# A change to a kernel

A Trainium2 kernel in raw Bass. Each change is traced through the code before it is run; then its result is given, and at the end why.

## The inputs

From the reference program:

~~~python
kernel_name = 'mk_gps_d2_gnn_r8_e9a270'
~~~

The reference program's inputs, by name, type and shape:

~~~text
x: float32 [1250, 512]
src: int32 [21250]
dst: int32 [21250]
L0_gnn_Wl1: float32 [512, 512]
L0_gnn_bl1: float32 [512]
L0_gnn_Wr1: float32 [512, 512]
L0_gnn_Wl2: float32 [512, 512]
L0_gnn_bl2: float32 [512]
L0_gnn_Wr2: float32 [512, 512]
L0_mix_Wq: float32 [512, 512]
L0_mix_Wk: float32 [512, 512]
L0_mix_Wv: float32 [512, 512]
L0_mix_W1: float32 [512, 512]
L0_mix_W2: float32 [512, 512]
L0_ffn_Wg: float32 [512, 8]
L0_ffn_bg: float32 [8]
L0_ffn_W1: float32 [8, 512, 256]
L0_ffn_b1: float32 [8, 256]
L0_ffn_W2: float32 [8, 256, 512]
L0_ffn_b2: float32 [8, 512]
L1_gnn_W1: float32 [512, 1024]
L1_gnn_b1: float32 [1024]
L1_gnn_W2: float32 [1024, 512]
L1_gnn_b2: float32 [512]
L1_mix_W_qk: float32 [1024, 512]
L1_ffn_ln_g: float32 [512]
L1_ffn_ln_b: float32 [512]
L1_ffn_Wq: float32 [512, 512]
L1_ffn_Wk: float32 [512, 512]
L1_ffn_Wv: float32 [512, 512]
L1_ffn_Wo: float32 [512, 512]
L1_ffn_qn_g: float32 [64]
L1_ffn_kn_g: float32 [64]
L1_ffn_gate_W: float32 [512, 8]
L1_ffn_gate_b: float32 [8]
L1_ffn_W1: float32 [8, 512, 256]
L1_ffn_b1: float32 [8, 256]
L1_ffn_W2: float32 [8, 256, 512]
L1_ffn_b2: float32 [8, 512]
~~~

## The kernel

This version passes the check below. Parts that the changes do not touch are left out, as marked.

~~~python
from contextlib import ExitStack
import concourse.bass as bass
from concourse import mybir
F32 = mybir.dt.float32
F32R = mybir.dt.float32r
BF16 = mybir.dt.bfloat16
F16 = mybir.dt.float16
I32 = mybir.dt.int32
ALU = mybir.AluOpType
ACT = mybir.ActivationFunctionType
AX_X = mybir.AxisListType.X
N = 1250
D = 512
TILE = 125
NT = N // TILE
# ... lines 16 to 31 left out
def build(nc, x, src, dst, L0_gnn_Wl1, L0_gnn_bl1, L0_gnn_Wr1, L0_gnn_Wl2, L0_gnn_bl2, L0_gnn_Wr2,
# ... lines 33 to 39 left out
    with ctx:
# ... lines 41 to 61 left out
        SLOT = 20480
        S = [A0 + 50016 + SLOT * k for k in range(6)]
# ... lines 64 to 81 left out
        xnT = Pair("xnT", [128, FB, N], S[2], SLOT)
# ... lines 83 to 148 left out
        X1 = at("X1", [125, NT, D], F32, S[5])
# ... lines 150 to 160 left out
        before = at("before", [125, E, E], F32, r0 + 1664)
# ... lines 162 to 204 left out
        xn2 = Pair("xn2", [125, NT, D], S[4], lo_at=S[0])
# ... lines 206 to 269 left out
        ln_var, ln_std, ln_xnf, ln_hi = sem("ln_var"), sem("ln_std"), sem("ln_xnf"), sem("ln_hi")
# ... lines 271 to 303 left out
        k_min, k_exped, k_hi, k_ready, k_used = (sem(n) for n in ("k_min", "k_exped", "k_hi", "k_ready", "k_used"))
# ... lines 305 to 390 left out
        lnno = {(s, i): NT * s + i for s in range(3) for i in range(NT)}
        lnno |= {(3 + s, i): 3 * NT + 2 * i + s for s in range(2) for i in range(NT)}
# ... lines 393 to 560 left out
        def _(sp):
# ... lines 562 to 578 left out
            for i in range(2, NT):
                sp.wait_ge(ln_xnf, i - 1)
# ... lines 581 to 683 left out
            for i in range(NT):
                r, n = out_no[("xn", i)]
                sp.wait_ge(ln_xnf, lnno[(1, i)] + 1)
# ... lines 687 to 713 left out
            for i in range(NT):
                r, n = out_no[("xm0", i)]
                sp.wait_ge(x2_done, i + 1)
                sp.dma_start(xdv[i], X1[:, i, :]).then_inc(x_out[r], 16)
# ... lines 718 to 742 left out
            stream("xa3", "xq", xev, xfv, xg, lambda i: sp.wait_ge(x3_sum, i + 1),
                   lambda i: sp.wait_ge(ln_xnf, lnno[(3, i)] + 1))
# ... lines 745 to 770 left out
        def _(pool):
# ... lines 772 to 888 left out
            for i in range(NT):
                completed(pool, ("xt", 2, i))
                pool.wait_ge(ln_hi, NT + i + 1)
                pool.tensor_tensor(xn2.lo[:, i, :], xn2.lo32[:, i, :], xn2.hi32[:, i, :], ALU.subtract)\
# ... lines 893 to 898 left out
            for i in range(NT):
                pool.tensor_tensor(xn2.lo32[:, i, :], xn2.hi32[:, i, :], xn2.lo[:, i, :].bitcast(F32), ALU.add)\
# ... lines 901 to 975 left out
        def _(act):
            def hi(key, dst_, src_):
                completed(act, key)
                act_his.append(key)
                act.activation(dst_, src_, ACT.Copy).then_inc(hi_done, 1)
            def ln_sqrt(s, i):
                n = lnno[(s, i)]
# ... lines 983 to 985 left out
            def ln_T_hi(s, i, T):
                key = ("xt", s, i)
                hi(key, T.hi[:, :, i * TILE:(i + 1) * TILE],
                   bank(key)[:, 0:FB * TILE].rearrange("p (b n) -> p b n", b=FB))
            def work_hi(key):
# ... lines 991 to 993 left out
                elif key[0] == "mi":
                    b = key[1]
                    act.wait_ge(mi_sum, b + 1)
                    act.activation(MI.hi[:, b, :], MI.lo32[:, b, :], ACT.Copy).then_inc(mi_hi, 1)
# ... lines 998 to 1000 left out
            for i in range(NT + 1):
                if i + 1 < NT:
                    ln_sqrt(0, i + 1)
                if i < NT:
                    act.wait_ge(ln_xnf, i + 1)
                    act.activation(xn.hi[:, i, :], xnf[i % 2][:], ACT.Copy).then_inc(ln_hi, 1)
                if i >= 1:
                    ln_T_hi(0, i - 1, xnT)
# ... lines 1009 to 1021 left out
            def context_hi(b):
                carried(act, ("cx", b))
                act.activation(ctxp.hi[:, b, :], cxt[:], ACT.Copy).then_inc(cx_hi, 1)
            k_exp(0)
            for b in range(FB):
# ... lines 1027 to 1042 left out
                drain(act.activation(c1f[:], bank(("c1", b)), ACT.Copy), ("c1", b))
# ... lines 1044 to 1053 left out
            for i in range(NT):
                if i + 1 < NT:
                    q_exp(i + 1)
                for key in torch_after(i):
# ... lines 1058 to 1062 left out
                    drain(act.activation(wout[n % 2][:, ib, :], bank(key), ACT.Copy), key)
# ... lines 1064 to 1067 left out
            act.activation(AT[:, 0:4, :], zero[0:TILE, 0:1].broadcast_to((TILE, 4 * N))
                           .rearrange("p (j n) -> p j n", j=4), ACT.Copy).then_inc(at_zero, 1)
# ... lines 1070 to 1102 left out
            def pair_high():
                act.wait_ge(wr1_in, 16)
                act.activation(WB.hi[:], WB.lo32[:], ACT.Copy).then_inc(pair_hi, 1)
# ... lines 1106 to 1122 left out
                    beside_out(key)
            act.wait_ge(deg_ready, 1)
            act.activation(dinc[:], dinc[:], ACT.Sqrt).then_inc(deg_root, 1)
            act.wait_ge(ones_ready, 1)
            act.wait_ge(moe_placed, 16)
            act.wait_ge(still_by_act, SETS - len(BY_DVE))
            n = 0
            for f in range(FB):
                for c, (o, w) in enumerate(CH):
                    n += 1
                    act.wait_ge(a1_sum, n)
                    act.activation(hT.hi[:, f, o:o + w], hT.lo32[:, f, o:o + w], ACT.Relu).then_inc(a1_hi, 1)
            act.wait_ge(deg_ready, 2)
            act.activation(CNTB[:], CNTB[:], ACT.Sqrt).then_inc(deg_root, 1)
            for i in range(NT):
                hi(("y2", i), y.hi[:, i, :], bank(("y2", i))[0:TILE, :])
            ln_sqrt(1, 0)
            for i in range(NT):
                if i + 1 < NT:
                    ln_sqrt(1, i + 1)
                key = ("xt", 1, i)
                completed(act, key)
                if i >= 2:
                    act.wait_ge(lg_tiles, i - 1)
                drain(act.activation(xT1[i % 2][:], bank(key)[:, 0:FB * TILE].rearrange("p (b n) -> p b n", b=FB),
                                     ACT.Copy), key)
            def gate_exp(s):
                act.wait_ge(lg_less, s + 1)
                act.activation(ex[s][:], lgt[s][:], ACT.Exp).then_inc(lg_exp, 1)
            def acc_starts(s):
                for c, (o, w) in enumerate(CH):
                    hi(("gt", s, c), gT[s].hi[:, o:o + w], bank(("gt", s, c))[0:E, 0:w])
                for i in range(NT):
                    key = ("ac", s, i)
                    completed(act, key)
                    drain(act.activation(acc[:, i, :], bank(key)[0:TILE, :], ACT.Copy), key)
            def hidden(s, e, e_, later, func):
                act.wait_ge(bias_placed, e_ + 1)
                for f in range(2):
                    if f == 1 and e == 0:
                        gate_exp(s)
                    for c, (o, w) in enumerate(CH):
                        key = ("hd", s, e, f, c)
                        completed(act, key, later)
                        b_ = BIAS + 2 * (e % 2) + f
                        drain(act.activation(hE[e % 2].lo32[:, f, o:o + w], bank(key)[:, 0:w], func,
                                             bias=cols[:, b_:b_ + 1]), key)
            def hiddens(s, func):
                hidden(s, 0, 0, 0, func)
                acc_starts(s)
                with act.Fori(0, PAIRS) as k:
                    hidden(s, 1, k * 2 + 1, k * 4, func)
                    hidden(s, 2, k * 2 + 2, k * 4, func)
                hidden(s, 7, 7, 0, func)
            gate_exp(0)
            for n in range(SLOTS + 3):
                if n < SLOTS:
                    key = ("xA", n)
                    completed(act, key)
                    if n >= 2:
                        completed(act, ("xB", n - 2))
                    drain(act.activation(xsT[n % 2][:], bank(key).rearrange("p (b n) -> p b n", b=FB), ACT.Copy), key)
                if 0 <= n - 2 < SLOTS:
                    m = n - 2
                    key = ("xC", m)
                    completed(act, key)
                    if m >= 2:
                        completed(act, ("xD", m - 2))
                    drain(act.activation(hidT[m % 2][:], bank(key)[:, 0:HID].rearrange("p (f n) -> p f n", f=2),
                                         ACT.Relu), key)
            act.wait_ge(unit_in[1], unit_no["Wqk1"][1])
            completed(act, ("xD", SLOTS - 1))
            for b in range(FB):
                act.activation(WB.hi[:, b, :], rawq1[:, b, :], ACT.Copy).then_inc(pair_hi, 1)
            def k_high(i):
                carried(act, ("k2", i))
                if i >= 2:
                    act.wait_ge(k_used, i - 1)
                act.activation(kp[i % 2].hi[:], kx[i % 2][:], ACT.Copy).then_inc(k_hi, 1)
            ln_sqrt(2, 0)
# ... lines 1203 to 1216 stand in the diff
                x_stored(act, ("xm0", i))
            for b in range(FB):
                hi(("kv", b), kv.hi[:, b, :], bank(("kv", b)))
            hi(("ks",), ksum.hi[:], bank(("ks",))[:, 0:2 * FB].rearrange("p (b a) -> p b a", b=FB))
            def q_exps(g, f):
                act.wait_ge(q_min, g * FB + f + 1)
                q_ = q2[g % 2].lo32[:, f, :]
                act.activation(q_, q_, ACT.Exp).then_inc(q_exped, 1)
            def q_his(g, f):
                carried(act, ("q2", g, f))
                act.activation(q2[g % 2].hi[:, f, :], q2[g % 2].lo32[:, f, :], ACT.Copy).then_inc(q_hi, 1)
            for g in range(NQ):
                for f in range(FB + 1):
                    if f < FB:
                        q_exps(g, f)
                    if f > 0:
                        q_his(g, f - 1)
                for i in (2 * g, 2 * g + 1):
                    act.wait_ge(xs_scaled, i + 1)
                    act.activation(xn2.hi[:, i, :], xn2.lo32[:, i, :], ACT.Copy).then_inc(xs_hi, 1)
            for n, (f, c) in enumerate(HX):
                o, w = CH[c]
                carried(act, ("z", f, c))
                act.activation(zT.hi[:, f, o:o + w], zT.lo32[:, f, o:o + w], ACT.Copy).then_inc(z_hi, 1)
            x_stored(act, ("xq", NT - 2))
            x_stored(act, ("xq", NT - 1))
            for hf in range(2):
                for f, c in HX:
                    o, w = CH[c]
                    key = ("h1", hf, f, c)
                    completed(act, key)
                    b_ = COL["gb1"] + FB * hf + f
                    drain(act.activation(h1T.lo32[:, f, o:o + w], bank(key)[:, 0:w], ACT.Relu,
                                         bias=ccol[:, b_:b_ + 1]), key)
                    carried(act, key)
                    act.activation(h1T.hi[:, f, o:o + w], h1T.lo32[:, f, o:o + w], ACT.Copy).then_inc(h1_hi, 1)
                for i in range(NT):
                    key = ("yy", hf, i)
                    if hf == 0:
                        completed(act, key)
                        drain(act.activation(y3.lo32[:, i, :], bank(key)[0:TILE, :], ACT.Copy,
                                             scale=dinc[:, i:i + 1]), key)
                    else:
                        carried(act, key)
                        act.activation(y3.hi[:, i, :], y3.lo32[:, i, :], ACT.Copy).then_inc(y3_hi, 1)
            def gained(i):
                key = ("xt", 4, i)
                completed(act, key)
                sl = slice(i * TILE, (i + 1) * TILE)
                for b in range(FB):
                    g_, b_ = COL["ln_g"] + b, COL["ln_b"] + b
                    ins = act.activation(hxT.lo32[:, b, sl], bank(key)[:, b * TILE:(b + 1) * TILE], ACT.Identity,
                                         bias=ccol[:, b_:b_ + 1], scale=ccol[:, g_:g_ + 1])
                drain(ins, key)
                carried(act, key)
                act.activation(hxT.hi[:, :, sl], hxT.lo32[:, :, sl], ACT.Copy).then_inc(hx_hi, 1)
            def v_out(i):
                completed(act, ("pv", i))
                drain(act.activation(V32[:, i, :], bank(("pv", i))[0:TILE, :], ACT.Copy), ("pv", i))
            for i in range(NT):
                ln_sqrt(3, i)
                ln_sqrt(4, i)
                if i >= 2:
                    gained(i - 2)
                if i >= 3:
                    v_out(i - 3)
            gained(NT - 2)
            v_out(NT - 3)
            gained(NT - 1)
            v_out(NT - 2)
            v_out(NT - 1)
            def squares(s, w, i):
                completed(act, ("p" + w, i))
                if i >= 2 or s:
                    act.wait_ge(unit_sum, NT * s + i - 1)
                act.activation(sqr[i % 2][:], bank(("p" + w, i))[0:TILE, :], ACT.Square).then_inc(squared, 1)
            def roots(s, i):
                c = 8 * (i % 2)
                act.wait_ge(unit_sum, NT * s + i + 1)
                act.activation(cols[0:TILE, 16 + c:24 + c], cols[0:TILE, c:c + 8], ACT.Sqrt).then_inc(unit_root, 1)
# ... lines 1297 to 1304 left out
            for n, (s, w, i) in enumerate(UNIT_TILES):
# ... lines 1306 to 1313 left out
                act.activation(dst_[up, even, sl], t_[up], ACT.Copy, scale=g_[up])
                act_his.append(key)
                act.activation(dst_[down, odd, sl], t_[down], ACT.Copy, scale=g_[down]).then_inc(hi_done, 1)
                if n + 2 < len(UNIT_TILES):
                    roots(UNIT_TILES[n + 2][0], UNIT_TILES[n + 2][2])
                if w == "k":
                    act.wait_ge(hi_done, len(act_his))
                    act.activation(KA[down, even, sl], KA32[up, even, sl], ACT.Copy)
                    act.activation(KA[up, odd, sl], KA32[down, odd, sl], ACT.Copy).then_inc(k_twice, 1)
# ... lines 1323 to 1328 left out
            def sums(n):
# ... lines 1330 to 1335 left out
                act.activation(SUM[up, 0:w], bank(("ov", b, c, 0))[down, 0:w], ACT.Copy)
                act.activation(SUM[down, 0:w], bank(("ov", b, c, 1))[up, 0:w], ACT.Copy).then_inc(sums_out, 1)
            def out_hi(n):
# ... lines 1339 to 1342 left out
                act.activation(OT[:, b, 0, o:o + w], OT32[:, b, 1, o:o + w], ACT.Copy).then_inc(ot_hi, 1)
            def tops(n):
# ... lines 1345 to 1351 left out
                act.activation(QX[n % 2][DH:DH + 1, 0, 0:w], bank(key)[0:1, 0:w], ACT.Copy)
                drain(act.activation(QX[n % 2][0:1, 1, 0:w], bank(key)[32:33, 0:w], ACT.Copy), key)
# ... lines 1354 to 1374 left out
        def _(dve):
# ... lines 1376 to 1386 left out
            def ln_stats(s, i, x_):
                n = lnno[(s, i)]
                st = LNS[n % 2]
                if n >= 2:
                    dve.wait_ge(ln_xnf, n - 1)
# ... lines 1392 to 1394 left out
            def ln_norm(s, i, x_, xnf_):
                n = lnno[(s, i)]
                st = LNS[n % 2]
                dve.wait_ge(ln_std, n + 1)
                link(dve.reciprocal(st[:, 10:11], st[:, 9:10]))
                dve.tensor_scalar(xnf_, x_, st[:, 6:7], st[:, 10:11], ALU.subtract, ALU.mult).then_inc(ln_xnf, 1)
            def ln_T_lo(s, i, T):
                key = ("xt", s, i)
                sl = slice(i * TILE, (i + 1) * TILE)
                lo(key, T.lo[:, :, sl], bank(key)[:, 0:FB * TILE].rearrange("p (b n) -> p b n", b=FB), T.hi32[:, :, sl])
# ... lines 1405 to 1426 left out
            for i in range(NT + 1):
# ... lines 1428 to 1430 left out
                if i < NT:
# ... lines 1432 to 1434 left out
                    ln_norm(0, i, xt_[i % 2][:], xnf[i % 2][:])
                    dve.wait_ge(ln_hi, i + 1)
                    dve.tensor_tensor(xn.lo[:, i, :], xnf[i % 2][:], xn.hi32[:, i, :], ALU.subtract)\
                        .then_inc(ln_lo, 1)
                if i >= 1:
                    ln_T_lo(0, i - 1, xnT)
# ... lines 1441 to 1665 left out
            def a2_x(i):
# ... lines 1667 to 1670 left out
                drain(dve.scalar_tensor_tensor(out=X1[:, i, :], in0=bank(("a2", i))[0:TILE, :],
# ... lines 1672 to 1674 left out
                ln_stats(1, i, X1[:, i, :])
            a2_x(0)
            for i in range(NT):
                ln_norm(1, i, X1[:, i, :], xnS[:, i, :])
# ... lines 1679 to 1763 left out
            link(dve.tensor_tensor(filledE[:], spread(total, (E, NT), 2), spread(posF[:, 0:NT], (E, NT), 1), ALU.is_gt))
            link(dve.tensor_reduce(count[:, 1, :], filledE[:], AX_X, ALU.add))
            link(dve.tensor_tensor(before[:], lower[:], spread(count[:, 1, :], (E, E), 1), ALU.mult))
            link(dve.tensor_reduce(count[:, 2, :], before[:], AX_X, ALU.add))
            link(dve.tensor_scalar(count[:, 3, :], count[:, 2, :], 128.0, None, ALU.mult))
            drain(dve.tensor_tensor(ranked[:], inner.rearrange("p (t e) -> p t e", t=NT),
                                    spread(count[:, 3, :], (NT, E), 1), ALU.add), key)
            carried(dve, key)
            link(dve.tensor_tensor(ranked[:], ranked[:], cumA[:, PAD:PAD + NT, :], ALU.add))
            link(dve.tensor_tensor(ranked[:], ranked[:], hot[:], ALU.mult))
            link(dve.tensor_reduce(posF[:, 0:NT], ranked[:], AX_X, ALU.add))
            link(dve.tensor_scalar(ownerF[:, 0:SLOTS - 1], levels[:, 1:SLOTS], 128.0, None, ALU.mult))
            link(dve.tensor_tensor(over16[:], spread(posF[:, 0:NT], (NT, SLOTS - 1), 2),
                                   spread(ownerF[:, 0:SLOTS - 1], (NT, SLOTS - 1), 1), ALU.is_ge))
            link(dve.tensor_reduce(posF[:, 10:10 + NT], over16[:], AX_X, ALU.add))
            link(dve.scalar_tensor_tensor(out=posF[:, 20:20 + NT], in0=posF[:, 10:10 + NT], scalar=-128.0,
                                          in1=posF[:, 0:NT], op0=ALU.mult, op1=ALU.add))
            link(dve.tensor_tensor(slotM[:], spread(posF[:, 10:10 + NT], (NT, SLOTS), 2),
                                   spread(levels[:, 0:SLOTS], (NT, SLOTS), 1), ALU.is_equal))
            link(dve.tensor_tensor(slotM[:], slotM[:], spread(ids[:], (NT, SLOTS), 2), ALU.mult))
            dve.tensor_tensor(hotR[:], spread(posF[:, 20:20 + NT], (NT, 128), 2), spread(iotaR[:], (NT, 128), 1),
                              ALU.is_equal).then_inc(routed, 1)
            link(dve.tensor_tensor(owner[:], spread(levels[:, 0:SLOTS], (SLOTS, E - 1), 2),
                                   spread(count[:, 2, 1:E], (SLOTS, E - 1), 1), ALU.is_ge))
            link(dve.tensor_reduce(ownerF[:, 0:SLOTS], owner[:], AX_X, ALU.add))
            link(dve.tensor_copy(slotE[0:1, 0:SLOTS], ownerF[0:1, 0:SLOTS]))
            link(dve.tensor_copy(pos[:], posF[:, 0:NT]))
            key = ("iv",)
            completed(dve, key)
            drain(dve.tensor_scalar(idxF[:], bank(key)[:, 0:SLOTS], float(N), None, ALU.add), key)
            carried(dve, key)
            dve.tensor_copy(idx[:], idxF[:]).then_inc(routed, 1)
            softmax_scale(0)
            with dve.If(fit == 1):
                for j in range(NT):
                    sl = slice(j * TILE, (j + 1) * TILE)
                    ins = dve.tensor_tensor(AT[:, j, sl], AT[:, j, sl].bitcast(F32), ident[0:TILE, 0:TILE], ALU.add)
                ins.then_inc(self_loops, 1)
            with dve.Else():
                for j in range(NT):
                    sl = slice(j * TILE, (j + 1) * TILE)
                    ins = dve.tensor_tensor(AT32[:, j, sl], AT32[:, j, sl], ident[0:TILE, 0:TILE], ALU.add)
                ins.then_inc(self_loops, 1)
            dve.wait_ge(routed, 3)
            dve.wait_ge(moe_placed, 16 * (1 + 2 * E + 2))
            for n in range(SLOTS + 3):
                if 0 <= n - 1 < SLOTS:
                    m = n - 1
                    e = dve.value_load(slotE[0:1, m:m + 1], min_val=0, max_val=E - 1)
                    key = ("xB", m)
                    completed(dve, key)
                    if m >= 2:
                        completed(dve, ("xC", m - 2))
                    drain(dve.tensor_tensor(hid[m % 2][:], bank(key)[:, 0:HID],
                                            B1all[:, bass.ds(e, 1), :].rearrange("p a n -> p (a n)"), ALU.add), key)
                if 0 <= n - 3 < SLOTS:
                    m = n - 3
                    e = dve.value_load(slotE[0:1, m:m + 1], min_val=0, max_val=E - 1)
                    key = ("xD", m)
                    completed(dve, key)
                    if m >= NXS:
                        dve.wait_ge(ys_out[m % NXS], 16 * (m // NXS))
                    drain(dve.tensor_tensor(ysl[m % NXS][:], bank(key),
                                            B2all[:, bass.ds(e, 1), :].rearrange("p a n -> p (a n)"), ALU.add), key)
            def last_added(s, i):
                key = ("eo", s, 7, i)
                dve.wait_ge(x2_sum, i + 1)
                completed(dve, key)
                drain(dve.scalar_tensor_tensor(out=X3[:, i, :], in0=bank(key)[0:TILE, :], scalar=gate[:, i, 7:8],
                                               in1=X3[:, i, :], op0=ALU.mult, op1=ALU.add), key)
            def row_landed(t):
                dve.wait_ge(rows_in[t % NXS], 16 * (len(range(t % NXS, SLOTS, NXS)) + t // NXS + 1))
            def x2_(i):
                row_landed(i)
                dve.scalar_tensor_tensor(out=X1[:, i, :], in0=yg[i % NXS][:], scalar=gred[0][:, 2, i:i + 1],
                                         in1=X1[:, i, :], op0=ALU.mult, op1=ALU.add).then_inc(x2_done, 1)
                dve.wait_ge(x2_done, i + 1)
                ln_stats(2, i, X1[:, i, :])
            for b in range(FB):
                dve.wait_ge(pair_hi, b + 2)
# ... lines 1844 to 1849 stand in the diff
                drain(dve.scalar_tensor_tensor(out=kx[i % 2][:], in0=bank(("k2", i))[0:TILE, :], scalar=0.0,
                                               in1=kx[i % 2][:], op0=ALU.max, op1=ALU.add), ("k2", i))
            def k_low(i):
                dve.wait_ge(k_hi, i + 1)
# ... lines 1854 to 1869 stand in the diff
            completed(dve, key)
            drain(dve.tensor_copy(ksrow[:], bank(key)[0:2, :]), key)
            for b in range(FB):
                lo(("kv", b), kv.lo[:, b, :], bank(("kv", b)), kv.hi32[:, b, :])
            lo(("ks",), ksum.lo[:], bank(("ks",))[:, 0:2 * FB].rearrange("p (b a) -> p b a", b=FB), ksum.hi32[:])
            def q_mins(g, f):
                completed(dve, ("q2", g, f))
                dve.tensor_scalar(q2[g % 2].lo32[:, f, :], bank(("q2", g, f))[:, 0:QC], 0.0, None, ALU.min)\
                    .then_inc(q_min, 1)
            def q_sums(g, f):
                q_ = q2[g % 2].lo32[:, f, :]
                dve.wait_ge(q_exped, g * FB + f + 1)
                drain(dve.scalar_tensor_tensor(out=q_, in0=bank(("q2", g, f))[:, 0:QC], scalar=0.0, in1=q_,
                                               op0=ALU.max, op1=ALU.add), ("q2", g, f))
            def q_los(g, f):
                q_ = q2[g % 2]
                dve.wait_ge(q_hi, g * FB + f + 1)
                dve.tensor_tensor(q_.lo[:, f, :], q_.lo32[:, f, :], q_.hi32[:, f, :], ALU.subtract).then_inc(q_ready, 1)
            def mixed(i):
                c = 24 + 2 * (i % 2)
                completed(dve, ("dn", i))
                drain(dve.tensor_scalar(cols[0:TILE, c:c + 1], bank(("dn", i))[0:TILE, 0:1], 1e-6, None, ALU.add),
                      ("dn", i))
                carried(dve, ("dn", i))
                link(dve.reciprocal(cols[0:TILE, c + 1:c + 2], cols[0:TILE, c:c + 1]))
                x_landed(dve, ("xq", i))
                completed(dve, ("mx", i))
                drain(dve.scalar_tensor_tensor(out=xq[i % 2][:], in0=bank(("mx", i))[0:TILE, :],
                                               scalar=cols[0:TILE, c + 1:c + 2], in1=xq[i % 2][:],
                                               op0=ALU.mult, op1=ALU.add), ("mx", i))
            for g in range(NQ + 1):
                if g < NQ:
                    if g >= 2:
                        completed(dve, ("mx", 2 * g - 3))
                    for f in range(FB + 2):
                        if f < FB:
                            q_mins(g, f)
                        if 0 < f <= FB:
                            q_sums(g, f - 1)
                        if f > 1:
                            q_los(g, f - 2)
                    for i in (2 * g, 2 * g + 1):
                        dve.wait_ge(xs_whole, i + 1)
                        dve.tensor_scalar(xn2.lo32[:, i, :], xn2.lo32[:, i, :], dinc[:, i:i + 1], None, ALU.mult)\
                            .then_inc(xs_scaled, 1)
                        dve.wait_ge(xs_hi, i + 1)
                        dve.tensor_tensor(xn2.lo[:, i, :], xn2.lo32[:, i, :], xn2.hi32[:, i, :], ALU.subtract)\
                            .then_inc(xs_ready, 1)
                if g > 0:
                    mixed(2 * g - 2)
                    mixed(2 * g - 1)
            dve.wait_ge(deg_root, 2)
            for n, (f, c) in enumerate(HX):
                o, w = CH[c]
                key = ("z", f, c)
                z_ = zT.lo32[:, f, o:o + w]
                completed(dve, key)
                drain(dve.tensor_tensor(z_, bank(key)[:, 0:w], CNTB[:, o:o + w], ALU.mult), key)
                dve.wait_ge(z_hi, n + 1)
                dve.tensor_tensor(zT.lo[:, f, o:o + w], z_, zT.hi32[:, f, o:o + w], ALU.subtract).then_inc(z_ready, 1)
            for hf in range(2):
                for n, (f, c) in enumerate(HX):
                    o, w = CH[c]
                    dve.wait_ge(h1_hi, hf * len(HX) + n + 1)
                    dve.tensor_tensor(h1T.lo[:, f, o:o + w], h1T.lo32[:, f, o:o + w], h1T.hi32[:, f, o:o + w],
                                      ALU.subtract).then_inc(h1_ready, 1)
                if hf == 0:
                    continue
                for i in range(NT):
                    key = ("yy", 1, i)
                    carried(dve, ("yy", 0, i))
                    completed(dve, key)
                    y_ = y3.lo32[:, i, :]
                    drain(dve.scalar_tensor_tensor(out=y_, in0=bank(key)[0:TILE, :], scalar=dinc[:, i:i + 1], in1=y_,
                                                   op0=ALU.mult, op1=ALU.add), key)
                    dve.wait_ge(y3_hi, i + 1)
                    dve.tensor_tensor(y3.lo[:, i, :], y_, y3.hi32[:, i, :], ALU.subtract).then_inc(y3_ready, 1)
            def hx_lo(i):
                sl = slice(i * TILE, (i + 1) * TILE)
                dve.wait_ge(hx_hi, i + 1)
# ... lines 1950 to 1952 left out
            for i in range(NT + 1):
# ... lines 1954 to 1963 left out
                if i >= 1:
                    if i >= 3:
                        completed(dve, ("xt", 4, i - 3))
                    ln_norm(4, i - 1, xnA[(i - 1) % 2][:], xnB[(i - 1) % 2][:])
                if i < NT:
                    ln_norm(3, i, xg[i % WIDE][:], xnA[i % 2][:])
                    dve.wait_ge(ln_xnf, lnno[(3, i)] + 1)
# ... lines 1971 to 2102 left out
        def _(pe):
# ... lines 2104 to 2123 left out
            def ln_T(s, i, xnf_):
                pe.wait_ge(ln_xnf, lnno[(s, i)] + 1)
# ... lines 2126 to 2169 left out
            def k_block(b):
                for c, (o, w) in enumerate(CH):
                    product(("k", b, c), opened(("k", b, c))[:, 0:w],
                            [(of(WA, al, kb, blk(b)), of(xnT, al, kb, slice(o, o + w))) for kb in range(FB)])
# ... lines 2174 to 2214 left out
            def q_tile(i):
                product(("q", i), opened(("q", i))[0:TILE, :],
                        [(of(xnT, al, kb, blk(i, TILE)), of(WB, al, kb, al)) for kb in range(FB)])
# ... lines 2218 to 2220 left out
            for i in range(NT):
# ... lines 2222 to 2234 left out
                for kb in range(FB):
                    mm3(o, of(xnT, al, kb, blk(i, TILE)), of(MI, al, kb, al), kb == 0, False)
# ... lines 2237 to 2269 left out
            def beside(key):
# ... lines 2271 to 2274 left out
                if key[0] == "y1":
                    product(key, opened(key)[0:TILE, :],
                            [(of(xnT, al, kb, blk(key[1], TILE)), of(WA, al, kb, al)) for kb in range(FB)])
                else:
                    _, f, c = key
                    o, w = CH[c]
                    product(key, opened(key)[:, 0:w],
                            [(of(WB, al, kb, blk(f)), of(xnT, al, kb, slice(o, o + w))) for kb in range(FB)])
# ... lines 2283 to 2484 left out
            def k2_tile(i):
                carried(pe, ("xt", 2, i))
                product(("k2", i), opened(("k2", i))[0:TILE, :],
                        [(of(xnT, al, kb, blk(i, TILE)), of(WB, al, kb, al)) for kb in range(FB)])
            def kv_tile(i):
                pe.wait_ge(xn2_lo, i + 1)
                pe.wait_ge(k_ready, i + 1)
# ... lines 2492 to 2496 left out
                for b in range(FB):
                    o = opened(("kv", b)) if i == 0 else bank(("kv", b))
                    ins = mm3(o, of(kp[i % 2], al, blk(b)), of(xn2, al, i, al), i == 0, i == NT - 1)
# ... lines 2500 to 2510 left out
            for i in range(NT + 3):
                if i < NT:
                    ln_T(2, i, xn2.lo32[:, i, :])
# ... lines 2514 to 2520 left out
            for g in range(NQ + 1):
                if g < NQ:
                    for f in range(FB):
                        if (g, f) == (0, 3):
                            ks_turned()
                        product(("q2", g, f), opened(("q2", g, f))[:, 0:QC],
                                [(of(WA, al, kb, blk(f)), of(xnT, al, kb, blk(g, QC))) for kb in range(FB)])
# ... lines 2528 to 2542 left out
            def _(fast_):
                for f, c in HX:
                    counts_moving(("z", f, c), xn2, f, c, fast_)
# ... lines 2546 to 2695 left out
~~~

## The check

Each version is built for the chip and then run in the instruction-level simulator with its race detector on. The run must end, and the outputs must be finite and agree with the reference within bounds. A version can fail by a data race, a semaphore race, a deadlock, NaN or inf, wrong values, a read of memory that it has not written, or a refusal by the build. The simulator fills memory that was never written with NaN and refuses most reads of bytes that still belong to an earlier tile. The race detector takes semaphore waits and drains, with what follows from them, as order. Queue order serves between TensorE's matmuls and transposes, except in the row-tile case below; on another engine it does not order a compute instruction's write after an earlier compute instruction's read, whatever the distance. It also counts as data races, when nothing orders them, two engines on one PSUM bank and 32-partition quadrant, reads included; two matmuls from different row tiles of one tiling mode into one bank and quadrant; and two Pool instructions in which different Q7 cores both read or both write the same 16 partitions, the cores being counted from each operand's start partition. A wait on an engine's compute instruction covers its earlier compute instructions. Most reads of SBUF or PSUM bytes last written under another tensor's name are refused, padding included.

## Change 1, to the kernel above

~~~diff
--- before.py
+++ after.py
@@ -1203,14 +1203,14 @@
             for i in range(NT + 4):
                 if 0 <= i - 3 < NT:
                     k_high(i - 3)
-                if 0 <= i - 1 < NT:
-                    ln_T_hi(2, i - 1, xnT)
+                if i < NT:
+                    act.wait_ge(ln_xnf, lnno[(2, i)] + 1)
+                    act.activation(xn2.hi[:, i, :], xn2.lo32[:, i, :], ACT.Copy).then_inc(ln_hi, 1)
                 if 0 <= i - 2 < NT:
                     act.wait_ge(k_min, i - 1)
                     act.activation(kx[i % 2][:], kx[i % 2][:], ACT.Exp).then_inc(k_exped, 1)
                 if i < NT:
-                    act.wait_ge(ln_xnf, lnno[(2, i)] + 1)
-                    act.activation(xn2.hi[:, i, :], xn2.lo32[:, i, :], ACT.Copy).then_inc(ln_hi, 1)
+                    ln_T_hi(2, i, xnT)
                 if i + 1 < NT:
                     ln_sqrt(2, i + 1)
             for i in range(NT - WIDE, NT):
@@ -1844,6 +1844,8 @@
                 dve.tensor_tensor(WB.lo[:, b, :], rawq1[:, b, :], WB.hi32[:, b, :], ALU.subtract).then_inc(pair_lo, 1)
             def k_below(i):
                 completed(dve, ("k2", i))
+                if i >= 2:
+                    dve.wait_ge(k_ready, i - 1)
                 dve.tensor_scalar(kx[i % 2][:], bank(("k2", i))[0:TILE, :], 0.0, None, ALU.min).then_inc(k_min, 1)
             def k_above(i):
                 dve.wait_ge(k_exped, i + 1)
@@ -1854,16 +1856,16 @@
                 dve.tensor_tensor(kp[i % 2].lo[:], kx[i % 2][:], kp[i % 2].hi32[:], ALU.subtract).then_inc(k_ready, 1)
             x2_(0)
             for i in range(NT + 4):
+                if 0 <= i - 1 < NT:
+                    ln_T_lo(2, i - 1, xnT)
+                if i < NT:
+                    ln_norm(2, i, X1[:, i, :], xn2.lo32[:, i, :])
                 if 0 <= i - 2 < NT:
                     k_below(i - 2)
                 if 0 <= i - 3 < NT:
                     k_low(i - 3)
-                if i < NT:
-                    ln_norm(2, i, X1[:, i, :], xn2.lo32[:, i, :])
                 if i + 1 < NT:
                     x2_(i + 1)
-                if 0 <= i - 1 < NT:
-                    ln_T_lo(2, i - 1, xnT)
                 if 0 <= i - 2 < NT:
                     k_above(i - 2)
             key = ("ka",)
~~~

### Trace

1. Hunks in diff order.
 - ACT loop: `xn2.hi` for tile i now follows `k_high(i-3)`. `ln_T_hi` moves from tile i-1 to tile i, and from before the Exp to after it. Touched: `xn2.hi`, `xnT.hi`, the xt banks, `ln_hi`, `hi_done`.
 - `k_below`: new `dve.wait_ge(k_ready, i - 1)` for i >= 2, guarding `kx[i % 2]`.
 - DVE loop: `ln_T_lo(2, i-1)` and `ln_norm(2, i)` move to the front. The order is now T_lo(i-1), norm(i), below(i-2), low(i-3), x2(i+1), above(i-2).

2. Trip counts. NT = 10, so i runs 0..13. Old T_hi covered tiles 0..9 at i = 1..10; new T_hi covers 0..9 at i = 0..9. T_lo still runs at i = 1..10. In this loop `act_his` receives only xt keys, still 0..9. DVE drains remain T_lo(i-1) then k_above(i-2) in each trip. Counts and their order are unchanged.

3. Does the new wait hang? `k_below(j)` needs `k_ready` j-1, so `k_low(j-2)`. Trip j+2 runs `k_below(j)`, trip j+1 runs `k_low(j-2)`. For j = 2: trip 4 waits for 1, given by `k_low(0)` in trip 3. For j = 9: trip 11 waits for 8, given by `k_low(7)` in trip 10. It is always earlier in DVE order.

4. Does ACT hang at `ln_T_hi(2, i)` in the same trip? It needs PE's `ln_T(2, i)`, which needs `ln_norm(2, i)`, second in DVE trip i. Trip 0: norm(0), PE transpose, T_hi(0), `ln_sqrt(2, 1)` after `x2_(1)`. Trip 5, DVE: T_lo(4) needs T_hi(4) from ACT trip 4; norm(5) needs `ln_sqrt(2, 5)` at the end of ACT trip 4; `k_below(3)` needs k2(3), hence T_lo(3) from DVE trip 4; `k_low(2)` needs `k_high(2)`, first in ACT trip 5. ACT trip 5 then takes `xn2.hi` 5, Exp(3) after `k_below(3)`, T_hi(5). No cycle.

5. Could bank reuse close one? The `opened` helper and PE lines 2514 to 2520 are left out. If xt(5) reuses k2(3)'s bank, its drain is `k_above(3)` in DVE trip 5, which needs Exp(3); that Exp now stands before T_hi(5) on ACT. If it reuses xt(4)'s bank, T_lo(4) is first in DVE trip 5. A PE `kv_tile(2)` before `ln_T(2, 5)` would need `k_low(2)`, which needs `k_high(2)`, first in ACT trip 5. Each choice resolves.

6. `kx`: what order was lost? T_lo(j), which frees k2(j), formerly followed `k_low(j-2)` in DVE trip j+1; now it precedes it. So k2(j) completing no longer covers that read, and on DVE the detector does not take queue order for a compute instruction's write after an earlier compute instruction's read. The new wait `k_ready, i - 1` covers exactly `k_low(j-2)`. ACT's read in `k_high(j-2)` precedes too, since `k_low` has `dve.wait_ge(k_hi, i + 1)`. Exp waits on `k_min`, `k_above` on `k_exped`, so both inherit the order.

7. `kp`: `k_high(j)` waits `k_used` j-1, so `kv_tile(j-2)` is finished, and that followed `k_ready` j-1. `k_low(j)` waits `k_hi`. Both kp halves stay ordered.

8. `xn2`: ACT reads `lo32` after `ln_xnf`; Pool overwrites it in place only after `completed(pool, ("xt", 2, i))` and `ln_hi` NT+i+1. The `ln_hi` increments remain tile by tile from ACT alone.

9. `xnT.hi` tile 0 is now written before `ln_sqrt(2, 1)`, losing the cover of `x2_(1)`; T_lo(0) similarly loses `x2_(2)`. Could `yg` lie there? The address of `yg` is left out. Both versions write tile 0 while later `x2_` reads remain, so those two reads were never a general cover. The xt completion, after norm(0), still precedes the write.

10. LN scratch: `ln_stats(2, i+1)` waits for norm(i-1) by `dve.wait_ge(ln_xnf, n - 1)`; norm(i) waits `ln_std`. Two slots suffice. PSUM: ACT reads the xt bank, then `lo` receives the same key with `T.hi32` as its operand; the body of `lo` is left out and unchanged.

11. Operands and shapes are the old ones, so no new refusal arises. The riskiest access is `k_below` rewriting `kx`, closed by `dve.wait_ge(k_ready, i - 1)`. Next is ACT waiting for its own trip's transpose, closed by `ln_norm(2, i)` standing ahead of `k_below`. The forecast is a pass.

Verdict before the run: it passes the check (chance of passing: 88 in 100).

### Result

The version passed the check. It also gave the right result on a Trainium2 chip.

## Why change 1 passed

A near version failed with a data race:

~~~text
RaceCondition: Single-core race (core 0)
WRITE(kx0_279) without proper synchronization with prior op READ(kx0_279) which is DVE instruction #760, but this WRITE is only synchronized with DVE instructions through #759.
Prior Instruction I-6564 : DVE TensorTensor wait:S[k_hi]>=7 out=[dt.float32r@kp0_lo_282_set:[[512, 125], [1, 512]]] in=[dt.float32@kx0_279_set:[[512, 125], [1, 512]], dt.float32@kp0_hi_281_set:[[512, 125], [1, 512]]] op=AluOpType.subtract  update:S[k_ready]++1
[cut]
~~~

From that version to this one:

~~~diff
--- before.py
+++ after.py
@@ -1845,4 +1845,6 @@
             def k_below(i):
                 completed(dve, ("k2", i))
+                if i >= 2:
+                    dve.wait_ge(k_ready, i - 1)
                 dve.tensor_scalar(kx[i % 2][:], bank(("k2", i))[0:TILE, :], 0.0, None, ALU.min).then_inc(k_min, 1)
             def k_above(i):
~~~

The place most easily broken is the reuse of `kx[i % 2]`. `k_below(j)` rewrites the buffer that `k_low(j-2)` reads as `in0`. In the old order `ln_T_lo(2, j)`, which the product for k2(j) must follow, stood on DVE after `k_low(j-2)`, so `completed(dve, ("k2", j))` also covered that read. The change puts `ln_T_lo` first in the trip, and that cover is gone. The added `dve.wait_ge(k_ready, i - 1)` replaces it: `k_low(j-2)` is the increment of `k_ready` to j-1.

The near version differs only by lacking those two lines. Its message names a write to `kx0` not ordered after DVE instruction #760, the subtract waiting `k_hi` >= 7, which is `k_low(6)`. The message prints no writer, but the next write to `kx0` is `k_below(8)`, and Exp(8) and `k_above(8)` follow it through `k_min` and `k_exped`. For j up to 7 an order was still left: `x2_(j+2)`, after `k_low(j-2)` in DVE trip j+1, has `dve.wait_ge(x2_done, i + 1)`; trip 9 has no `x2_`, so j = 8 is the first to race. With the wait, `k_below(8)` needs `k_ready` >= 7, exactly that subtract.

The rule comes from the check: off TensorE, queue order does not order a compute instruction's write after an earlier compute instruction's read. The VectorE page calls the DRAIN "not a data-visibility fence", but what it measured is read-after-write; no chip run of the near version is shown.

The trace in hindsight. The forecast was right. Step 6 decided it: it found the lost cover and matched the wait to `k_low(j-2)`, and the near version's message confirms this at j = 8. Step 3's counts hold: `k_below(9)` in trip 11 waits for 8, given by `k_low(7)` in trip 10. Step 4's order shows no cycle. Steps 5, 9 and 10 rested partly on left-out lines: the bank choice and PE's loop, the address of `yg`, the body of `lo`. The result settles the doubts of steps 5 and 9 as far as this check goes: no deadlock and no race was found.

To carry over. When instructions on one engine are reordered in a double-buffered loop, check whether another engine's completion wait had been covering a buffer's last read only through the old order, and whether a wait that covers that reader (its own increment or that of a later compute instruction of its engine) or an explicit drain replaces it.
